# A change to a kernel

A Trainium2 kernel in raw Bass. Each change is traced through the code before it is run; then its result is given, and at the end why.

## The inputs

From the reference program:

~~~python
kernel_name = 'mk_xattn_seq_d1_seqx_r4_2f29ba'
~~~

The reference program's inputs, by name, type and shape:

~~~text
x: float32 [8, 256, 512]
ctx_2048: float32 [8, 256, 512]
L0_xattn_ln1_w: float32 [512]
L0_xattn_ln1_b: float32 [512]
L0_xattn_ln2_w: float32 [512]
L0_xattn_ln2_b: float32 [512]
L0_xattn_maa_x: float32 [512]
L0_xattn_maa_w1: float32 [512, 160]
L0_xattn_maa_w2: float32 [5, 32, 512]
L0_xattn_maa_stack: float32 [5, 512]
L0_xattn_time_decay: float32 [512]
L0_xattn_decay_w1: float32 [512, 64]
L0_xattn_decay_w2: float32 [64, 512]
L0_xattn_faaaa: float32 [32, 16]
L0_xattn_Wr: float32 [512, 512]
L0_xattn_Wk: float32 [512, 512]
L0_xattn_Wv: float32 [512, 512]
L0_xattn_Wg: float32 [512, 512]
L0_xattn_Wo: float32 [512, 512]
L0_xattn_gn_w: float32 [512]
L0_xattn_gn_b: float32 [512]
L0_xattn_ffn_maa_k: float32 [512]
L0_xattn_ffn_maa_r: float32 [512]
L0_xattn_ffn_Wk: float32 [512, 512]
L0_xattn_ffn_Wr: float32 [512, 512]
L0_xattn_ffn_Wv: float32 [512, 512]
~~~

## The kernel

This version passes the check below. Parts that the changes do not touch are left out, as marked.

~~~python
from contextlib import ExitStack
import numpy as np
import concourse.bass as bass
from concourse import mybir
ALU = mybir.AluOpType
ACT = mybir.ActivationFunctionType
AX = mybir.AxisListType
F32 = mybir.dt.float32
B, L, E, H = 8, 256, 512, 32
S = E // H
P = 128
C = E // P
T = L // P
# ... lines 14 to 16 left out
PAIRS = B // 2 - 1
# ... lines 18 to 26 stand in the diff
RG = 2
PER = P // (RG * CH)
ROOT = 12
ORDER = dict(
    tensor=dict(
        first="""
# ... lines 33 to 63 stand in the diff
            f_mix2 b_sq0 f_k b_sq1 b_gn f_mix3 f_v b_norm2 f_r b_fk f_mix4 b_fr""".split(),
        last="""
            b_vtok b_ktok b_decays b_kv0 b_kv1 b_rcopy b_exp b_g b_sq0 b_sq1 b_gn b_norm2 b_fk b_fr""".split()),
)
def spread(ap, axis, n):
    shape = list(ap.shape)
    shape[axis] = n
    return ap.broadcast_to(shape)
def wkv_kernel(nc, x, cols, s0, w1, w2a, w2b, dw1, dw2, wk, wv, wr, wg, wo, fk, fr, fv, ident, headmask, tokmask, out):
    with ExitStack() as ctx:
        def sb(name, shape):
            return ctx.enter_context(nc.sbuf_tensor(name, shape, F32))
        def sem(name):
            return ctx.enter_context(nc.semaphore(name))
        cols_s = sb("cols_s", [P, C, NCOLS])
        s0_s = sb("s0_s", [P, B, C, S])
# ... lines 80 to 86 stand in the diff
        dw1_s = sb("dw1_s", [P, C, DEC])
        dw2_s = sb("dw2_s", [DEC, E])
        big = {n: sb(n + "_s", [P, C, E]) for n in ("wk", "wv", "wr", "wg", "wo", "fk", "fr", "fv")}
# ... lines 90 to 93 left out
        xt = sb("xt", [P, 2, T, E])
        st1 = sb("st1", [P, T, 6])
# ... lines 96 to 102 stand in the diff
        thA = sb("thA", [P, L])
# ... lines 104 to 111 stand in the diff
        half = sb("half", [P, 4096])
        rsplit = sb("rsplit", [P, 2 * C * L + 2 * CH])
        kvs = sb("kvs", [P, S, C, NC])
# ... lines 115 to 118 left out
        gvar = sb("gvar", [P, T * H])
        gve = sb("gve", [P, T * H])
        grs = sb("grs", [P, T * H])
        cen = ktok
        x1 = tot[:, :].rearrange("p (t e) -> p t e", t=T)
        st2 = sb("st2", [P, T, 6])
# ... lines 125 to 131 stand in the diff
        xr = vexp[:, 1, :, :].rearrange("p t e -> p (t e)").rearrange("p (c l) -> p c l", c=C)
        kk = xk
        rr = vexp[:, 2, :, :]
        sq = rr
        yb = vexp[:, 3, :, :].rearrange("p t e -> p (t e)").rearrange("p (c l) -> p c l", c=C)
        sx2 = yb
# ... lines 138 to 158 stand in the diff
            "rs2_ready xhat2_ready xhat2T_ready xn2T_ready sx2_ready xk_ready xr_ready fr_ready rr_ready fk_ready "
            "relu_ready kk_ready fv_ready mul_ready out_ready stored").split()
        s_ = {n: sem(n) for n in names}
        def blocks(ap, m):
            return ap.rearrange("p (n two m) -> p n two m", two=2, m=m)
        def totals(m):
# ... lines 165 to 176 stand in the diff
        def chunk_states(bank, t, n, at):
            return bank.rearrange("p (t c n k) -> p t c n k", t=T, c=C, n=PER)[:, t, :, 0:n, at:at + S]
        block = ctx.enter_context(nc.Block())
        def walk(eng, steps, order):
            def run(front, back, order=order["main"]):
                for name in order:
                    which = {"f": front, "b": back}.get(name[0], front or back)
                    if which is not None:
                        steps[name](*which)
# ... lines 186 to 191 left out
        def last(b):
            return isinstance(b, int) and b == B - 1
        def first(b):
            return isinstance(b, int) and b == 0
        slot_read = (("projr_ready", 1), ("projg_ready", 1), ("lora_ready", 0), ("dec1_ready", 0), ("projk_ready", 0))
        @block.sync
        def _(sp):
# ... lines 199 to 206 left out
            sp.dma_start(dw1_s[:], dw1).then_inc(w_loaded["dw"], 16)
            sp.dma_start(dw2_s[:], dw2).then_inc(w_loaded["dw"], 16)
            load_x(1, 1)
            sp.dma_start(s0_s[:], s0).then_inc(w_loaded["s0"], 16)
            for n, src in (("wk", wk), ("wv", wv), ("wr", wr), ("wg", wg), ("wo", wo), ("fr", fr), ("fk", fk),
                           ("fv", fv)):
                sp.dma_start(big[n][:], src).then_inc(w_loaded[n], 16)
            def store(b):
                sp.wait_ge(s_["out_ready"], T * b + T)
                sp.dma_start(out[b].rearrange("(t p) e -> p t e", p=P), outt).then_inc(s_["stored"], 16)
# ... lines 217 to 231 stand in the diff
        @block.gpsimd
        def _(pool):
            nc.gpsimd.memset(half_s[:], -0.5).then_inc(half_ready, 1)
            nc.gpsimd.memset(eps_s[:], EPS).then_inc(half_ready, 1)
            nc.gpsimd.memset(rsplit[:], 0.0).then_inc(masks_ready, 1)
            nc.gpsimd.memset(dsh[:], 0.0).then_inc(masks_ready, 1)
            pool.wait_ge(half_ready, 2)
            def inverse_root(mv_ready, mv, ve, ve_ready, rs, rs_ready, b):
                pool.wait_ge(mv_ready, b + 1)
                nc.gpsimd.tensor_tensor(ve, mv, eps_s[:, 0:ve.shape[1]], ALU.add).then_inc(ve_ready, 1)
                pool.wait_ge(ve_ready, b + 1)
                nc.gpsimd.tensor_tensor(rs, ve, half_s[:, 0:ve.shape[1]], ALU.pow).then_inc(rs_ready, 1)
            def f_stats(b, par, n):
                inverse_root(s_["mv1_ready"], mv1[:, :, 1], ve1[:], s_["ve1_ready"], rs1[:], s_["rs1_ready"], b)
# ... lines 246 to 254 stand in the diff
                    return
# ... lines 256 to 259 left out
            def f_mix(j):
                def run(b, par, n):
                    if first(b):
                        return
                    pool.wait_ge(s_["mixe_ready"], NMIX * b + j + 1)
                    slot = xmix[:, j % 3]
                    nc.gpsimd.tensor_tensor(slot, slot, sx[:], ALU.mult).then_inc(s_["mixm_ready"], 1)
                    pool.wait_ge(s_["mixm_ready"], NMIX * b + j + 1)
# ... lines 268 to 308 stand in the diff
            def b_s0(b, par, n):
                pool.wait_ge(w_loaded["s0"], 16)
                if not first(b):
# ... lines 312 to 315 left out
            def b_wo(t):
                def run(b, par, n):
                    inverse_root(s_["mv2_ready"], mv2[:, t:t + 1, 1], ve2[:, t:t + 1], s_["ve2_ready"],
                                 rs2[:, t:t + 1], s_["rs2_ready"], T * b + t)
# ... lines 320 to 326 stand in the diff
        @block.tensor
        def _(pe):
            def transpose_tokens(dst, src, tiles=range(T)):
# ... lines 330 to 354 left out
            def f_norm(b, par, n):
# ... lines 356 to 362 left out
            def f_lora(b, par, n):
# ... lines 364 to 390 left out
            def f_dec1(b, par, n):
# ... lines 392 to 400 left out
            def f_dec2(b, par, n):
# ... lines 402 to 409 left out
                def run(b, par, n):
                    if c == 0:
                        loaded(weight)
                        pe.wait_ge(s_["mix_ready"], NMIX * b + j + 1)
                        pe.wait_ge(s_[read], b + 1)
                    ins = project(FB, big[weight], xmix[:, j % 3], [c])
                    if c == C - 1:
                        ins.then_inc(s_[done], 1)
                return run
            def b_g(c):
                def run(b, par, n):
                    if last(b):
                        pe.wait_ge(s_["ktok_ready"], b + 1)
# ... lines 423 to 449 stand in the diff
                pe.wait_ge(s_["v_ready"], b + 1)
                if not last(b):
                    pe.wait_ge(s_["th_ready"], 2 * b + 4)
                else:
                    pe.wait_ge(s_["r_ready"], b + 1)
                transpose_tokens(FB, vT[:, :]).then_inc(s_["vtokT_ready"], 1)
            def b_ktok(b, par, n):
                pe.wait_ge(s_["step_ready"], 4 * b + 4)
                pe.wait_ge(s_["vexp_ready"], b + 1)
                if not last(b):
                    pe.wait_ge(s_["dech_ready"], b + 2)
                transpose_tokens(FB, kT[:, :]).then_inc(s_["ktokT_ready"], 1)
            def b_kv(t):
# ... lines 463 to 469 stand in the diff
                                rows, at = slice(64 * r, 64 * r + 64), slice(c * P + 32 * g, c * P + 32 * g + 32)
                                ins = nc.tensor.matmul((BA, BB)[r][32 * g:32 * g + 32, t * E + c * P:t * E + c * P + P],
                                                       ktok[rows, t, at], vexp[rows, :, t, at], start=True, stop=True)
# ... lines 473 to 485 stand in the diff
                    pe.wait_ge(s_["expa_ready" if q == 0 else "expd_ready"], b + 1)
                    if q == 0:
                        pe.wait_ge(s_["step_ready"], 4 * b + 4)
                        pe.wait_ge(s_["rcopy_ready"], b + 1)
                    for t in range(T):
                        for c in range(2 * q, 2 * q + 2):
                            for two in range(2):
                                for g in range(P // 32):
                                    at = two * C * L + c * L + t * P + 32 * g
# ... lines 495 to 502 left out
                def run(b, par, n):
                    pe.wait_ge(s_["nrm_ready"], T * b + t + 1)
                    transpose_channels(BA, cen, [t]).then_inc(s_["nrmT_ready"], 1)
                return run
            def b_wo(t):
                def run(b, par, n):
                    loaded("wo")
                    pe.wait_ge(s_["y_ready"], b + 1)
                    project_tokens(BA, big["wo"], yb, [t]).then_inc(s_["wo_ready"], 1)
                return run
            def b_norm2(t):
                def run(b, par, n):
                    pe.wait_ge(s_["xhat2_ready"], T * b + t + 1)
                    transpose_channels(BB, xhat2, [t]).then_inc(s_["xhat2T_ready"], 1)
# ... lines 517 to 526 left out
                def run(b, par, n):
                    loaded("fv")
                    pe.wait_ge(s_["kk_ready"], b + 1)
                    if not last(b):
                        pe.wait_ge(s_["mixe_ready"], NMIX * (b + 2))
                    project_tokens(FA, big["fv"], kk, [t]).then_inc(s_["fv_ready"], 1)
                return run
            def warm(n):
                def run(b, par, _):
                    pe.wait_ge(c_loaded, 16 * 4)
                    if not first(b):
                        pe.wait_ge(s_["out_ready"], T * (B - 1))
                    for _ in range(n):
                        nc.tensor.matmul((BB if first(b) else FA)[:, 0:P], ident_s[:], hm_s[:], start=True, stop=True)
                return run
            steps = dict(f_norm=f_norm, f_lora=f_lora, f_dec1=f_dec1, f_dec2=f_dec2,
                         b_vtok=b_vtok, b_ktok=b_ktok, b_acc=b_acc, b_fk=b_fk, b_fr=b_fr)
# ... lines 544 to 557 left out
        def _(act):
            def col(i):
                return lambda c: cols_s[:, c, i:i + 1]
            def f_norm(b, par, n):
# ... lines 562 to 573 left out
            def f_lora(b, par, n):
# ... lines 575 to 577 left out
                nc.scalar.activation(thA[:], FB[:, 0:L], ACT.Tanh).then_inc(s_["th_ready"], 1)
                ins = nc.scalar.activation(thB[:], FB[0:LORA, 512:512 + L], ACT.Tanh)
                ins.then_inc(s_["th_ready"], 1)
            def f_dec1(b, par, n):
                act.wait_ge(s_["dec1_ready"], b + 1)
                nc.scalar.activation(dech[:], FB[0:DEC, 0:L], ACT.Tanh).then_inc(s_["dech_ready"], 1)
# ... lines 584 to 590 stand in the diff
                ins.then_inc(s_["wexp_ready"], 1)
                act.wait_ge(s_["wexp_ready"], b + 1)
                nc.scalar.activation(wT[:, :], wT[:, :], ACT.Exp, scale=-1.0).then_inc(s_["w_ready"], 1)
            def f_proj(done, dst, ready, used, per):
                def run(b, par, n):
                    act.wait_ge(s_[done], b + 1)
                    if not first(b):
                        act.wait_ge(s_[used], per * b)
                    nc.scalar.copy(dst[:, :], FB[:]).then_inc(s_[ready], 1)
                return run
# ... lines 601 to 613 left out
            def b_g(b, par, n):
# ... lines 615 to 618 left out
            def b_vtok(b, par, n):
# ... lines 620 to 623 left out
                for i in range(PER):
                    ins = nc.scalar.activation(vexp[:, i, :, :].rearrange("p t e -> p (t e)"), FB[:], ACT.Copy,
                                               scale=cm_s[:, i:i + 1])
                ins.then_inc(s_["vexp_ready"], 1)
            def b_rcopy(b, par, n):
                act.wait_ge(s_["step_ready"], 4 * b + 3)
                if not first(b):
                    act.wait_ge(s_["attT_ready"], T * b)
                src = rT[:, :].rearrange("p (q two s) -> p two q s", two=2, s=CH)
# ... lines 633 to 639 stand in the diff
            def b_ktok(b, par, n):
                act.wait_ge(s_["ktokT_ready"], b + 1)
                nc.scalar.copy(ktok[:, :, :].rearrange("p t e -> p (t e)"), FB[:]).then_inc(s_["ktok_ready"], 1)
            def b_kv(t):
                def run(b, par, n):
                    act.wait_ge(s_["kv_ready"], T * b + t + 1)
                    if t == 0 and not first(b):
                        act.wait_ge(s_["expd_ready"], b)
# ... lines 648 to 654 stand in the diff
                                                       scale=pm_s[:, off // S:off // S + 1])
                    ins.then_inc(s_["kvhalf_ready"], 1)
# ... lines 657 to 663 stand in the diff
                                               scale=hm_s[:, S * h:S * h + 1])
                ins.then_inc(s_["expa_ready"], 1)
            def b_sq(t):
                def run(b, par, n):
                    act.wait_ge(s_["cen_ready"], T * b + t + 1)
                    nc.scalar.activation(sq[:, t, :], cen[:, t, :], ACT.Square,
                                         scale=S ** -0.5).then_inc(s_["sq_ready"], 1)
# ... lines 671 to 677 left out
            def b_norm2(b, par, n):
                act.wait_ge(s_["xhat2T_ready"], T * b + T)
                nc.scalar.activation(xn2T[:, :, 0:1], cols_s[:, :, bass.ds(PREV_FFN + b, 1)], ACT.Copy)
                for c in range(C):
                    ins = nc.scalar.activation(xn2T[:, c, 1:L + 1], BB[:, c * L:(c + 1) * L], ACT.Identity,
                                               bias=col(LN2_B)(c), scale=col(LN2_W)(c))
                ins.then_inc(s_["xn2T_ready"], 1)
# ... lines 685 to 701 stand in the diff
            walk(act, steps, ORDER["scalar"])
        @block.vector
        def _(dve):
# ... lines 705 to 718 left out
            def f_stats(b, par, n):
                if first(b):
                    dve.wait_ge(c_loaded, 16 * 4)
                    nc.vector.tensor_reduce(pm_s[:], hm_s[:, :].rearrange("p (h two s) -> p two h s", two=2, s=S)[:, :, :, 0],
                                            AX.X, ALU.add).then_inc(masks_ready, 1)
                dve.wait_ge(x_loaded[par], 16 * n + 16)
                stats(xt[:, par], st1, s_["st1_ready"], mv1, s_["mv1_ready"], b)
# ... lines 726 to 732 stand in the diff
                    dve.wait_ge(c_loaded, 16 * 4)
# ... lines 734 to 737 left out
                if not first(b):
                    dve.wait_ge(s_["projv_ready"], b)
# ... lines 740 to 744 left out
            def f_mix(j):
                def run(b, par, n):
# ... lines 747 to 758 left out
                    for cs, ready in ((slice(0, C // 2), "mixm_ready"), (slice(C // 2, C), "mix_ready")):
                        slot = xmix[:, j % 3, cs, :]
                        nc.vector.tensor_tensor(slot, slot, xnT[:, cs, 1:L + 1], ALU.add).then_inc(s_[ready], 1)
                return run
            def b_gate(b, par, n):
# ... lines 764 to 771 left out
            def decay_receptances(m):
                r = blocks(rT[:, :], m)[:, :, 1, :]
                return nc.vector.tensor_tensor(r, r, spread(blocks(first_of(m), 1)[:, :, 0, :], 2, m), ALU.mult)
            def decay_totals(m):
# ... lines 776 to 782 stand in the diff
                        dve.wait_ge(s_["w_ready"], b + 1)
                        if not first(b):
                            dve.wait_ge(s_["out_ready"], T * b)
                    else:
                        dve.wait_ge(s_["step_ready"], 4 * b + m.bit_length() - 1)
                    if m < CH // 2:
                        decay_totals(m)
                        decay_keys(m)
                        decay_receptances(m).then_inc(s_["step_ready"], 1)
                        return
                    if first(b):
                        dve.wait_ge(masks_ready, 4)
# ... lines 795 to 798 left out
                    w = totals(m).rearrange("p (q two s) -> p two q s", two=2, s=2)[:, :, :, 0:1]
                    if not first(b):
                        dve.wait_ge(s_["attT_ready"], T * b)
# ... lines 802 to 837 stand in the diff
                new = kvs[:, :, :, 1:NC].rearrange("p d c n -> p (d c) n")
                nc.vector.tensor_tensor(new, new, kvodd[:, :, :, 1:NC].rearrange("p d c n -> p (d c) n"),
                                        ALU.add).then_inc(s_["kvs_ready"], 1)
            def b_scan(b, par, n):
                dve.wait_ge(s_["kvs_ready"], b + 1)
# ... lines 843 to 845 left out
                nc.vector.tensor_tensor_scan(flat, decays, flat, 0.0, ALU.mult, ALU.add).then_inc(s_["scan_ready"], 1)
            def b_exp(b, par, n):
                dve.wait_ge(s_["scan_ready"], b + 1)
                dve.wait_ge(s_["kv_ready"], T * b + T)
                for c in (2, 3):
                    src = kvs[:, :, c, :].rearrange("p d n -> p n d").unsqueeze(2)
# ... lines 852 to 875 left out
            def b_cen(t):
                hs = slice(t * H, (t + 1) * H)
                bank = BA[:, t * E:(t + 1) * E]
                def run(b, par, n):
                    dve.wait_ge(s_["attT_ready"], T * b + t + 1)
                    nc.vector.tensor_reduce(gsum[:, hs], heads(bank), AX.X, ALU.add).then_inc(s_["gsum_ready"], 1)
                    dve.wait_ge(s_["gsum_ready"], T * b + t + 1)
                    nc.vector.scalar_tensor_tensor(out=heads(cen[:, t, :]), in0=spread(gsum[:, hs].unsqueeze(2), 2, S),
                                                   scalar=-1.0 / S, in1=heads(bank), op0=ALU.mult,
                                                   op1=ALU.add).then_inc(s_["cen_ready"], 1)
                return run
            def b_var(t):
                def run(b, par, n):
                    dve.wait_ge(s_["sq_ready"], T * b + t + 1)
                    nc.vector.tensor_reduce(gvar[:, t * H:(t + 1) * H], heads(sq[:, t, :]), AX.X,
                                            ALU.add).then_inc(s_["gvar_ready"], 1)
# ... lines 892 to 896 left out
                def run(b, par, n):
                    cen3 = heads(cen[:, t, :])
                    nc.vector.tensor_tensor(cen3, cen3, spread(grs[:, t * H:(t + 1) * H].unsqueeze(2), 2, S),
                                            ALU.mult).then_inc(s_["nrm_ready"], 1)
# ... lines 901 to 908 left out
                def run(b, par, n):
                    dve.wait_ge(s_["wo_ready"], T * b + t + 1)
                    nc.vector.tensor_tensor(x1[:, t, :], BA[:, t * E:(t + 1) * E], xt[:, par, t, :],
                                            ALU.add).then_inc(s_["x1_ready"], 1)
                    dve.wait_ge(s_["x1_ready"], T * b + t + 1)
                    stats(x1, st2, s_["st2_ready"], mv2, s_["mv2_ready"], T * b + t, [t])
                return run
            def b_xhat2(t):
                def run(b, par, n):
                    dve.wait_ge(s_["rs2_ready"], T * b + t + 1)
                    norm(xhat2, x1, mv2, rs2, [t]).then_inc(s_["xhat2_ready"], 1)
# ... lines 920 to 931 left out
            def b_out(t):
                def run(b, par, n):
                    dve.wait_ge(s_["rr_ready"], b + 1)
                    dve.wait_ge(s_["fv_ready"], T * b + t + 1)
                    nc.vector.scalar_tensor_tensor(out=rr[:, t, :], in0=rr[:, t, :], scalar=1.0,
                                                   in1=FA[:, t * E:(t + 1) * E], op0=ALU.add,
                                                   op1=ALU.mult).then_inc(s_["mul_ready"], 1)
                    dve.wait_ge(s_["mul_ready"], T * b + t + 1)
                    nc.vector.scalar_tensor_tensor(out=outt[:, t, :], in0=rr[:, t, :], scalar=0.5, in1=x1[:, t, :],
                                                   op0=ALU.mult, op1=ALU.add).then_inc(s_["out_ready"], 1)
                return run
            steps = dict(f_stats=f_stats, f_norm=f_norm, f_xin=f_xin, b_gate=b_gate, b_root=b_root, b_gn=b_gn,
                         b_norm2=b_norm2, b_kv=b_kv, b_scan=b_scan, b_exp=b_exp)
            for t in range(T):
                steps.update({f"b_cen{t}": b_cen(t), f"b_var{t}": b_var(t), f"b_nrm{t}": b_nrm(t),
# ... lines 947 to 953 stand in the diff
# ... lines 954 to 956 left out
    ctx = a["ctx_2048"]
# ... lines 958 to 978 left out
    args = [nc.dram_tensor(k, v.shape, mybir.dt.from_np(v.dtype), kind="ExternalInput").ap()
            for k, v in arrays.items()]
    args.append(nc.dram_tensor("out", (B, L, E), F32, kind="ExternalOutput").ap())
# ... lines 982 to 984 left out
~~~

## The check

Each version is built for the chip and then run in the instruction-level simulator with its race detector on. The run must end, and the outputs must be finite and agree with the reference within bounds. A version can fail by a data race, a semaphore race, a deadlock, NaN or inf, wrong values, a read of memory that it has not written, or a refusal by the build. The simulator fills memory that was never written with NaN and refuses most reads of bytes that still belong to an earlier tile.

## Change 1, to the kernel above

~~~diff
--- before.py
+++ after.py
@@ -18,9 +18,11 @@
 (LN1_W, LN1_B, LN2_W, LN2_B, MAA_X, MAA_STACK, TIME_DECAY, FAAAA, GN_W, GN_B, FFN_MAA_K, FFN_MAA_R,
  PREV_ATT, PREV_FFN, NCOLS) = (0, 1, 2, 3, 4, 5, 10, 11, 12, 13, 14, 15, 16, 16 + B, 16 + 2 * B)
 MIXES = (1, 0, 2, 3, 4)
-DIRECT = ((0, 0, 4), (1, 0, 4), (2, 0, 4), (4, 0, 2), (4, 2, 2), (8, 0, 1), (8, 1, 1), (8, 2, 1), (8, 3, 1))
+DIRECT = (((0, 0, 0), (1, 0, 256)), ((2, 0, 0),), ((4, 0, 0),), ((8, 0, 0),), ((8, 1, 0),))
 ND = len(DIRECT)
-LAST_ODD = (ND - 2) // 2 * 2 + 1
+ADDS = (1, 2, 4, 8)
+NG = P // 32
+Q = L // NG
 LEVELS = (16, 32, 64, 128)
 CH = 16
 NC = L // CH
@@ -33,31 +35,28 @@
             warm6 f_norm warm14 warm4 f_lora f_m20 warm8 f_m21 f_dec1 f_dec2 warm2 f_m22 f_k0 f_k1 f_k2 f_k3
             f_m23 f_v0 f_v1 f_v2 f_v3 f_m24 f_r0 f_r1 f_r2 f_r3""".split(),
         main="""
-            b_g0 b_score0 b_g1 b_g2 b_score1 f_norm b_g3 b_score2 b_score3 b_score4 f_lora b_vtok f_m20 b_score5
-            b_score6 b_score7 f_m21 b_score8 f_dec1 b_ktok f_m22 b_kv0 b_kv1 f_dec2 f_k0 f_k1 f_k2 f_k3 b_acc
+            b_g0 b_score0 b_g1 b_g2 b_score1 f_norm b_g3 b_score2 b_score3 b_score4 f_lora b_vtok f_m20 f_m21 f_dec1 b_ktok f_m22 b_kv0 b_kv1 f_dec2 f_k0 f_k1 f_k2 f_k3 b_acc
             b_apply0 b_apply1 f_v0 f_v1 f_v2 b_gn0 b_gn1 f_m23 f_v3 b_wo0 b_wo1 f_m24 b_norm20 f_r0 b_norm21
             f_r1 f_r2 f_r3 b_fk b_fr b_fv0 b_fv1""".split(),
         last="""
-            b_score0 b_score1 warm14 b_score2 b_score3 warm8 b_score4 b_score5 b_vtok b_score6 b_score7 b_score8
-            b_ktok b_kv0 b_kv1 b_g0 b_g1 b_acc b_g2 warm20 b_g3 b_apply0 b_apply1 b_gn0 b_gn1 b_wo0 b_wo1
+            b_score0 b_score1 warm14 b_score2 b_score3 warm8 b_score4 b_vtok b_ktok b_kv0 b_kv1 b_g0 b_g1 b_acc b_g2 warm20 b_g3 b_apply0 b_apply1 b_gn0 b_gn1 b_wo0 b_wo1
             b_norm20 b_norm21 b_fk b_fr b_fv0 b_fv1""".split()),
     vector=dict(
         main="""
-            b_step1 f_stats f_norm b_step2 b_mul0 b_mul1 b_gate b_mul2 f_xin b_step4 f_mix0 b_red2 b_mul3 f_mix1
-            b_mul4 b_red3 b_red4 b_mul5 b_mul6 b_red5 b_red6 b_step8 f_mix2 b_mul7 b_mul8 b_red7 b_red8 b_kv
+            b_step1 f_stats f_norm b_step2 b_mul0 b_mul1 b_gate b_red1 f_xin b_step4 b_mul2 f_mix0 b_red2 b_step8 b_mul3 f_mix1
+            b_red3 b_mul4 b_red4 f_mix2 b_kv
             b_scan b_exp f_mix3 b_cen0 b_cen1 b_var0 b_var1 b_root b_nrm0 b_nrm1 b_gn b_wo0 b_xhat20 f_mix4
             b_wo1 b_xhat21 b_norm2 b_out0 b_out1""".split(),
         last="""
-            b_step1 b_mul0 b_mul1 b_step2 b_mul2 b_red2 b_step4 b_mul3 b_red3 b_mul4 b_red4 b_mul5 b_red5 b_mul6
-            b_mul7 b_step8 b_red6 b_mul8 b_red7 b_red8 b_kv b_scan b_exp b_gate b_cen0 b_cen1 b_var0 b_var1
+            b_step1 b_mul0 b_step2 b_mul1 b_red1 b_step4 b_mul2 b_red2 b_step8 b_mul3 b_red3 b_mul4 b_red4 b_kv b_scan b_exp b_gate b_cen0 b_cen1 b_var0 b_var1
             b_root b_nrm0 b_nrm1 b_gn b_wo0 b_xhat20 b_wo1 b_xhat21 b_norm2 b_out0 b_out1""".split()),
     gpsimd=dict(
         main="""
-            b_prod0 b_prod1 b_prod2 f_stats b_prod3 b_prod4 f_sx b_prod5 b_prod6 b_prod7 b_prod8 f_mix0 f_mix1
-            b_add1 b_add2 b_add3 b_s0 b_add4 b_add5 b_add6 b_add7 b_add8 f_mix2 f_mix3 b_wo0 b_wo1 f_mix4""".split(),
+            b_prod0 b_prod1 b_prod2 f_stats b_prod3 b_prod4 f_sx f_mix0 f_mix1
+            b_add1 b_add2 b_add3 b_s0 b_add4 f_mix2 f_mix3 b_wo0 b_wo1 f_mix4""".split(),
         last="""
-            b_prod0 b_prod1 b_prod2 b_prod3 b_prod4 b_prod5 b_prod6 b_prod7 b_add1 b_prod8 b_add2 b_add3 b_s0
-            b_add4 b_add5 b_add6 b_add7 b_add8 b_wo0 b_wo1""".split()),
+            b_prod0 b_prod1 b_prod2 b_prod3 b_prod4 b_add1 b_add2 b_add3 b_s0
+            b_add4 b_wo0 b_wo1""".split()),
     scalar=dict(
         main="""
             f_norm b_g f_lora f_mix0 b_rcopy b_vtok f_mix1 f_dec1 b_ktok b_decays b_kv0 b_kv1 f_dec2 b_exp
@@ -80,7 +79,6 @@
         ident_s = sb("ident_s", [P, P])
         hm_s = sb("hm_s", [P, P])
         tm_s = sb("tm_s", [P, 7])
-        u_s = sb("u_s", [P, C, P])
         w1_s = sb("w1_s", [P, C, NMIX * LORA])
         w2a_s = sb("w2a_s", [P, E])
         w2b_s = sb("w2b_s", [LORA, E])
@@ -96,7 +94,6 @@
         mv1 = sb("mv1", [P, T, 2])
         ve1 = sb("ve1", [P, T])
         rs1 = sb("rs1", [P, T])
-        xhat = sb("xhat", [P, T, E])
         xnT = sb("xnT", [P, C, L + 1])
         sx = sb("sx", [P, C, L])
         xmix = sb("xmix", [P, 3, C, L])
@@ -104,8 +101,10 @@
         thB = sb("thB", [LORA, L])
         dech = sb("dech", [DEC, L])
         rT, kT, vT, wT, gT = (sb(n, [P, C * L]) for n in ("rT", "kT", "vT", "wT", "gT"))
-        pp = sb("pp", [P, 3, 1024])
+        pp = sb("pp", [P, 2, 2048])
         acc = sb("acc", [P, C * L])
+        xhat = acc[:, :].rearrange("p (t e) -> p t e", t=T)
+        vp = sb("vp", [P, C * L])
         tot = sb("tot", [P, 1024])
         ktok = sb("ktok", [P, T, E])
         vexp = sb("vexp", [P, PER, T, E])
@@ -125,7 +124,7 @@
         mv2 = sb("mv2", [P, T, 2])
         ve2 = sb("ve2", [P, T])
         rs2 = sb("rs2", [P, T])
-        xn2T = half[:, 0:C * (L + 1)].rearrange("p (c l) -> p c l", c=C)
+        xn2T = half[:, 2048:2048 + C * (L + 1)].rearrange("p (c l) -> p c l", c=C)
         adds = half[:, 2048:4096]
         xhat2 = cen
         xk = vexp[:, 0, :, :].rearrange("p t e -> p (t e)").rearrange("p (c l) -> p c l", c=C)
@@ -138,21 +137,22 @@
         outt = vexp[:, 3, :, :]
         state = (half[:, :].rearrange("p (c n k) -> p c n k", c=2, n=NC),
                  vexp[:, :, :, :].rearrange("p q t e -> p (q t e)").rearrange("p (c n k) -> p c n k", c=2, n=NC))
-        kvodd = pp[:, 0, :].rearrange("p (d c n) -> p d c n", d=S, c=C)
-        decays = pp[:, 1, :]
-        FA, FB, BA, BB = (ctx.enter_context(nc.psum_tensor(n, [P, 1024], F32)) for n in ("FA", "FB", "BA", "BB"))
+        kvodd = pp[:, 0, 0:1024].rearrange("p (d c n) -> p d c n", d=S, c=C)
+        decays = pp[:, 0, 1024:2048]
+        FA, FB = (ctx.enter_context(nc.psum_tensor(n, [P, 1024], F32)) for n in ("FA", "FB"))
+        BAB = ctx.enter_context(nc.psum_tensor("BAB", [P, 2048], F32))
+        BA, BB = BAB[:, 0:1024], BAB[:, 1024:2048]
         c_loaded = sem("c_loaded")
         w_loaded = {n: sem(n + "_loaded") for n in
                     ("s0", "w1", "w2", "dw", "wk", "wv", "wr", "wg", "wo", "fk", "fr", "fv")}
         x_loaded = [sem("x_loaded0"), sem("x_loaded1")]
         half_ready = sem("half_ready")
         masks_ready = sem("masks_ready")
-        u_ready = sem("u_ready")
         names = (
             "st1_ready mv1_ready ve1_ready rs1_ready xhat_ready xhatT_ready xnT_ready sx_ready xin_ready lora_ready "
             "th_ready m2_ready mixe_ready mixm_ready mix_ready dech_ready dec1_ready dec2_ready wexp_ready w_ready "
             "k_ready v_ready r_ready gate_ready g_ready projk_ready projv_ready projr_ready projg_ready "
-            "p_ready score_ready q_ready qs_ready acc_ready step_ready rcopy_ready vtokT_ready vexp_ready ktokT_ready "
+            "vp_ready p_ready score_ready q_ready qs_ready acc_ready step_ready rcopy_ready vtokT_ready vexp_ready ktokT_ready "
             "ktok_ready kv_ready kvhalf_ready kvs_ready decays_ready s0_ready scan_ready expa_ready expd_ready accT_ready attT_ready "
             "gsum_ready cen_ready sq_ready gvar_ready "
             "root_ready nrm_ready nrmT_ready y1_ready y_ready wo_ready x1_ready st2_ready mv2_ready ve2_ready "
@@ -165,12 +165,10 @@
             at = sum(C * L // q for q in (2, 4, 8, 16, 32, 64, 128) if q < m)
             return tot[:, at:at + C * L // m]
         def added(i):
-            at = [0]
-            for m, _, n in DIRECT[1:]:
-                at.append(at[-1] + n * L // 2)
-            return adds[:, at[i - 1]:at[i]]
-        def product(i):
-            return wT[:, :] if i % 2 == 0 else half[:, 0:1024]
+            return adds[:, 512 * i:512 * i + 512]
+        product = half[:, 0:2048]
+        ru = half[:, 0:C * L]
+        groups = BAB[:, :].rearrange("p (g x) -> p g x", g=NG)
         def parities(at, n):
             v = rsplit[:, 0:2 * (C * L + CH)].rearrange("p (two x) -> p two x", two=2)[:, :, 0:C * L]
             return v.rearrange("p two (q s) -> p two q s", s=2 * CH)[:, :, :, at:at + n]
@@ -217,15 +215,29 @@
             def reload(b, par):
                 sp.wait_ge(s_["x1_ready"], T * (b - 1))
                 load_x(b, par)
+            def prime(b):
+                sp.wait_ge(s_["v_ready"], b + 1)
+                v = vT[:, :].rearrange("p (c l) -> p c l", c=C)
+                to = vp[:, :].rearrange("p (g c q) -> p g c q", g=NG, c=C)
+                for j in range(NG):
+                    for g in range(NG):
+                        sp.dma_start(to[32 * j:32 * j + 32, g], v[32 * g:32 * g + 32, :, Q * j:Q * j + Q]
+                                     ).then_inc(s_["vp_ready"], 16)
+            prime(0)
+            prime(1)
             reload(2, 0)
             store(0)
             with sp.Fori(0, PAIRS - 1) as j:
+                prime(2 * j + 2)
                 reload(2 * j + 3, 1)
                 store(2 * j + 1)
+                prime(2 * j + 3)
                 reload(2 * j + 4, 0)
                 store(2 * j + 2)
+            prime(B - 2)
             reload(B - 1, 1)
             store(B - 3)
+            prime(B - 1)
             store(B - 2)
             store(B - 1)
             sp.wait_ge(s_["stored"], 16 * B)
@@ -246,9 +258,6 @@
             def f_sx(b, par, n):
                 if first(b):
                     pool.wait_ge(c_loaded, 16 * 4)
-                    for c in range(C):
-                        nc.gpsimd.tensor_tensor(u_s[:, c, :], hm_s[:], spread(cols_s[:, c, FAAAA:FAAAA + 1], 1, P),
-                                                ALU.mult).then_inc(u_ready, 1)
                     heads = hm_s[:, :].rearrange("p (two n s) -> p two n s", two=RG, s=S)
                     nc.gpsimd.tensor_tensor(cm_s[:], heads[:, 0, :, 0], heads[:, 1, :, 0],
                                             ALU.add).then_inc(masks_ready, 1)
@@ -268,41 +277,44 @@
                     nc.gpsimd.tensor_tensor(slot, slot, xnT[:, :, 1:L + 1], ALU.add).then_inc(s_["mix_ready"], 1)
                 return run
             def b_prod(i):
-                m, c0, nc_ = DIRECT[i]
-                def run(b, par, n):
-                    r, k = rT[:, c0 * L:(c0 + nc_) * L], kT[:, c0 * L:(c0 + nc_) * L]
-                    if m == 0:
+                def run(b, par, n):
+                    if i == 0:
                         pool.wait_ge(s_["r_ready"], b + 1)
                         pool.wait_ge(s_["k_ready"], b + 1)
-                    elif m > 1 and c0 == 0:
-                        pool.wait_ge(s_["step_ready"], 4 * b + {2: 1, 4: 2, 8: 3}[m])
-                    if i >= 3 or not first(b):
-                        pool.wait_ge(s_["score_ready"], ND * b + i - 2)
-                    if i < 2 and not first(b):
-                        pool.wait_ge(s_["kvs_ready" if i == 0 else "scan_ready"], b)
-                    slot = pp[:, i % 3, :]
-                    if m == 0:
-                        ins = nc.gpsimd.tensor_tensor(slot, r, k, ALU.mult)
-                    elif m == 1:
-                        ins = nc.gpsimd.tensor_tensor(slot[:, 0:C * L // 2], blocks(r, 1)[:, :, 1, 0],
-                                                      blocks(k, 1)[:, :, 0, 0], ALU.mult)
+                    elif i < 4:
+                        pool.wait_ge(s_["step_ready"], 4 * b + i)
+                    if i >= 2 or not first(b):
+                        pool.wait_ge(s_["score_ready"], ND * b + i - 1)
+                    if i == 0 and not first(b):
+                        pool.wait_ge(s_["kvs_ready"], b)
+                        pool.wait_ge(s_["scan_ready"], b)
+                    at = 0
+                    for m, par2, _ in DIRECT[i]:
+                        if m == 0:
+                            ins = nc.gpsimd.tensor_tensor(pp[:, i % 2, 0:C * L], ru, kT[:, :], ALU.mult)
+                            at += C * L
+                        elif m == 1:
+                            ins = nc.gpsimd.tensor_tensor(pp[:, i % 2, at:at + C * L // 2], blocks(rT[:, :], 1)[:, :, 1, 0],
+                                                          blocks(kT[:, :], 1)[:, :, 0, 0], ALU.mult)
+                        else:
+                            r, k = blocks(rT[:, :], m)[:, :, 1, :], blocks(kT[:, :], m)[:, :, 0, :]
+                            if m == 8:
+                                r, k = (a.rearrange("p (n two) m -> p two n m", two=2)[:, par2] for a in (r, k))
+                            size = r.shape[1] * m * m
+                            ins = nc.gpsimd.tensor_tensor(
+                                pp[:, i % 2, 0:size].rearrange("p (n i j) -> p n i j", i=m, j=m),
+                                spread(r.unsqueeze(3), 3, m), spread(k.unsqueeze(2), 2, m), ALU.mult)
+                    ins.then_inc(s_["p_ready"], 1)
+                return run
+            def b_add(i):
+                m = ADDS[i]
+                def run(b, par, n):
+                    if m == 1:
+                        pool.wait_ge(s_["q_ready"], ND * b + 1)
                     else:
-                        ins = nc.gpsimd.tensor_tensor(
-                            slot.rearrange("p (n i j) -> p n i j", i=m, j=m),
-                            spread(blocks(r, m)[:, :, 1, :].unsqueeze(3), 3, m),
-                            spread(blocks(k, m)[:, :, 0, :].unsqueeze(2), 2, m), ALU.mult)
-                    ins.then_inc(s_["p_ready"], 1)
-                return run
-            def b_add(i):
-                m, c0, nc_ = DIRECT[i]
-                def run(b, par, n):
-                    if m == 1:
-                        pool.wait_ge(s_["q_ready"], ND * b + i + 1)
-                    else:
-                        pool.wait_ge(s_["qs_ready"], (ND - 2) * b + i - 1)
-                    if i > 1:
-                        pool.wait_ge(s_["acc_ready"], (ND - 1) * b + i - 1)
-                    a = blocks(acc[:, c0 * L:(c0 + nc_) * L], m)[:, :, 1, :]
+                        pool.wait_ge(s_["qs_ready"], (ND - 1) * b + (1, 2, 4)[i - 1])
+                        pool.wait_ge(s_["acc_ready"], len(ADDS) * b + i)
+                    a = blocks(acc[:, :], m)[:, :, 1, :]
                     nc.gpsimd.tensor_tensor(a, a, added(i).rearrange("p (n m) -> p n m", m=m),
                                             ALU.add).then_inc(s_["acc_ready"], 1)
                 return run
@@ -320,7 +332,7 @@
                 return run
             steps = dict(f_stats=f_stats, f_sx=f_sx, b_s0=b_s0)
             steps.update({f"b_wo{t}": b_wo(t) for t in range(T)})
-            steps.update({f"b_add{i}": b_add(i) for i in range(1, ND)})
+            steps.update({f"b_add{i + 1}": b_add(i) for i in range(len(ADDS))})
             steps.update({f"f_mix{j}": f_mix(j) for j in range(NMIX)})
             steps.update({f"b_prod{i}": b_prod(i) for i in range(ND)})
             walk(pool, steps, ORDER["gpsimd"])
@@ -423,27 +435,25 @@
                     proj("r_ready", 4, "wg", "projg_ready", c)(b, par, n)
                 return run
             def b_score(i):
-                m, c0, nc_ = DIRECT[i]
-                dst = BA if i % 2 == 0 else BB
-                def run(b, par, n):
+                def run(b, par, n):
+                    pe.wait_ge(masks_ready, 4)
                     pe.wait_ge(s_["p_ready"], ND * b + i + 1)
                     if i == 0:
-                        pe.wait_ge(u_ready, C)
                         pe.wait_ge(s_["rr_ready"], b)
-                    elif i == 1:
                         if not first(b):
                             pe.wait_ge(s_["relu_ready"], b)
                     else:
-                        pe.wait_ge(s_["q_ready"], ND * b + i - 1)
-                    slot = pp[:, i % 3, :]
-                    if m == 0:
-                        for c in range(C):
-                            ins = nc.tensor.matmul(dst[:, c * L:(c + 1) * L], u_s[:, c, :], slot[:, c * L:(c + 1) * L],
-                                                   start=True, stop=True)
-                    else:
-                        for h in range(1 if m == 1 else 2):
-                            ins = nc.tensor.matmul(dst[:, h * 512:(h + 1) * 512], hm_s[:],
-                                                   slot[:, h * 512:(h + 1) * 512], start=True, stop=True)
+                        pe.wait_ge(s_["q_ready"], ND * b + i)
+                    at = 0
+                    for m, _, to in DIRECT[i]:
+                        w = {0: Q, 1: Q // 2, 2: Q, 4: 2 * Q, 8: 2 * Q}[m]
+                        moving = pp[:, i % 2, at:at + C * NG * w].rearrange("p (c j w) -> p c j w", c=C, j=NG)
+                        at += C * NG * w
+                        for j in range(NG):
+                            for g in range(NG):
+                                rows = slice(32 * g, 32 * g + 32)
+                                ins = nc.tensor.matmul(groups[32 * j:32 * j + 32, g, to:to + C * w], hm_s[rows, rows],
+                                                       moving[rows, :, j, :], start=True, stop=True)
                     ins.then_inc(s_["score_ready"], 1)
                 return run
             def b_vtok(b, par, n):
@@ -463,7 +473,7 @@
                 def run(b, par, n):
                     pe.wait_ge(masks_ready, 4)
                     pe.wait_ge(s_["ktok_ready"], b + 1)
-                    pe.wait_ge(s_["q_ready"], ND * b + ND)
+                    pe.wait_ge(s_["q_ready"], ND * (b + 1))
                     for c in range(C):
                         for g in range(P // 32):
                             for r in range(RG):
@@ -473,13 +483,16 @@
                     ins.then_inc(s_["kv_ready"], 1)
                 return run
             def b_acc(b, par, n):
-                pe.wait_ge(s_["acc_ready"], (ND - 1) * (b + 1))
+                pe.wait_ge(s_["acc_ready"], len(ADDS) * (b + 1))
                 pe.wait_ge(s_["kvs_ready"], b + 1)
-                for t in range(T):
-                    for c in range(C):
-                        ins = nc.tensor.matmul(BA[:, t * E + c * P:t * E + (c + 1) * P],
-                                               acc[:, c * L + t * P:c * L + (t + 1) * P], ident_s[:],
-                                               start=(c == 0), stop=False, skip_group_check=True)
+                a = acc[:, :].rearrange("p (g c q) -> p g c q", g=NG, c=C)
+                for c in range(C):
+                    for g in range(NG):
+                        for j in (0, 2, 1, 3):
+                            t, rows, to = j // 2, slice(32 * j, 32 * j + 32), slice(Q * (j % 2), Q * (j % 2) + Q)
+                            at = t * E + c * P + 32 * g
+                            ins = nc.tensor.matmul(BA[to, at:at + 32], a[rows, g, c, :], ident_s[rows, rows],
+                                                   start=(c == 0 and g == 0), stop=False, skip_group_check=True)
                 ins.then_inc(s_["accT_ready"], 1)
             def b_apply(q):
                 def run(b, par, n):
@@ -584,7 +597,7 @@
             def f_dec2(b, par, n):
                 act.wait_ge(s_["dec2_ready"], b + 1)
                 if not first(b):
-                    act.wait_ge(s_["qs_ready"], (ND - 2) * b)
+                    act.wait_ge(s_["step_ready"], 4 * b - 3)
                 for c in range(C):
                     ins = nc.scalar.activation(wT[:, c * L:(c + 1) * L], FB[:, c * L:(c + 1) * L], ACT.Exp,
                                                bias=col(TIME_DECAY)(c))
@@ -633,7 +646,7 @@
                 nc.scalar.copy(parities(0, CH // 2), src[:, :, :, 0:CH // 2]).then_inc(s_["rcopy_ready"], 1)
             def b_decays(b, par, n):
                 act.wait_ge(s_["step_ready"], 4 * b + 4)
-                act.wait_ge(s_["score_ready"], ND * b + 8)
+                act.wait_ge(s_["score_ready"], ND * (b + 1))
                 nc.scalar.copy(decays.rearrange("p (d k) -> p d k", d=S),
                                spread(dsh[:, :, :].rearrange("p c n -> p (c n)").unsqueeze(1), 1, S)
                                ).then_inc(s_["decays_ready"], 1)
@@ -648,7 +661,7 @@
                     for r in range(RG):
                         at = t * (NC // T) + r * PER + 1
                         k = min(PER, NC - at)
-                        bank = (BA, BB)[r][:, :]
+                        bank = (BA, BB)[r]
                         for dst, off in ((kvs[:, :, :, :], 0), (kvodd, S)):
                             ins = nc.scalar.activation(dst[:, :, :, at:at + k].rearrange("p d c n -> p c n d"),
                                                        chunk_states(bank, t, k, off), ACT.Copy,
@@ -657,7 +670,7 @@
                 return run
             def b_exp(b, par, n):
                 act.wait_ge(s_["scan_ready"], b + 1)
-                act.wait_ge(s_["acc_ready"], (ND - 1) * (b + 1))
+                act.wait_ge(s_["acc_ready"], len(ADDS) * (b + 1))
                 src = kvs[:, :, 0:2, :].rearrange("p d c n -> p c n d")
                 for h in range(HP):
                     ins = nc.scalar.activation(state[0][:, :, :, S * h:S * h + S], src, ACT.Copy,
@@ -685,17 +698,28 @@
             def b_fk(b, par, n):
                 act.wait_ge(s_["fk_ready"], b + 1)
                 kf = kk.rearrange("p c l -> p (c l)")
-                nc.scalar.activation(kf, BB[:], ACT.Relu).then_inc(s_["relu_ready"], 1)
+                nc.scalar.activation(kf, BB, ACT.Relu).then_inc(s_["relu_ready"], 1)
                 act.wait_ge(s_["relu_ready"], b + 1)
                 nc.scalar.activation(kf, kf, ACT.Square).then_inc(s_["kk_ready"], 1)
             def b_fr(b, par, n):
                 act.wait_ge(s_["fr_ready"], b + 1)
-                nc.scalar.activation(rr.rearrange("p t e -> p (t e)"), BA[:], ACT.Tanh,
+                nc.scalar.activation(rr.rearrange("p t e -> p (t e)"), BA, ACT.Tanh,
                                      scale=0.5).then_inc(s_["rr_ready"], 1)
+            def f_v(b, par, n):
+                if not first(b):
+                    act.wait_ge(s_["vtokT_ready"], b)
+                f_proj("projv_ready", vT, "v_ready", "q_ready", ND)(b, par, n)
+            def f_r(b, par, n):
+                act.wait_ge(s_["projr_ready"], b + 1)
+                if not first(b):
+                    act.wait_ge(s_["attT_ready"], T * b)
+                for c in range(C):
+                    nc.scalar.activation(ru[:, c * L:(c + 1) * L], FB[:, c * L:(c + 1) * L], ACT.Copy, scale=col(FAAAA)(c))
+                f_proj("projr_ready", rT, "r_ready", "step_ready", 4)(b, par, n)
             steps = dict(f_norm=f_norm, f_lora=f_lora, f_dec1=f_dec1, f_dec2=f_dec2,
                          f_k=f_proj("projk_ready", kT, "k_ready", "ktokT_ready", 1),
-                         f_v=f_proj("projv_ready", vT, "v_ready", "q_ready", ND),
-                         f_r=f_proj("projr_ready", rT, "r_ready", "step_ready", 4), b_g=b_g,
+                         f_v=f_v,
+                         f_r=f_r, b_g=b_g,
                          b_vtok=b_vtok, b_rcopy=b_rcopy, b_decays=b_decays, b_ktok=b_ktok, b_kv0=b_kv(0), b_kv1=b_kv(1), b_exp=b_exp, b_sq0=b_sq(0), b_sq1=b_sq(1), b_gn=b_gn, b_norm2=b_norm2, b_fk=b_fk,
                          b_fr=b_fr)
             steps.update({f"f_mix{j}": f_mix(j) for j in range(NMIX)})
@@ -726,7 +750,7 @@
             def f_norm(b, par, n):
                 dve.wait_ge(s_["rs1_ready"], b + 1)
                 if not first(b):
-                    dve.wait_ge(s_["xhatT_ready"], b)
+                    dve.wait_ge(s_["accT_ready"], b - 1)
                 norm(xhat, xt[:, par], mv1, rs1).then_inc(s_["xhat_ready"], 1)
             def f_xin(b, par, n):
                 if first(b):
@@ -776,7 +800,7 @@
                 w = blocks(first_of(m), 1)
                 return nc.vector.tensor_tensor(totals(2 * m), w[:, :, 0, 0], w[:, :, 1, 0], ALU.mult)
             def b_step(m):
-                last = max(i for i, piece in enumerate(DIRECT) if piece[0] == m)
+                last = max(i for i, piece in enumerate(DIRECT) if piece[-1][0] == m)
                 def run(b, par, n):
                     dve.wait_ge(s_["p_ready"], ND * b + last + 1)
                     if m == 1:
@@ -802,36 +826,47 @@
                     nc.vector.tensor_tensor(parities(m, m), r, spread(w, 3, m), ALU.mult).then_inc(s_["step_ready"], 1)
                 return run
             def b_mul(i):
-                m, c0, nc_ = DIRECT[i]
-                src = BA if i % 2 == 0 else BB
-                def run(b, par, n):
-                    if m == 0:
-                        dve.wait_ge(s_["v_ready"], b + 1)
-                        dve.wait_ge(s_["score_ready"], ND * b + 1)
+                def run(b, par, n):
+                    dve.wait_ge(s_["score_ready"], ND * b + i + 1)
+                    v = vp[:, :]
+                    if i == 0:
+                        dve.wait_ge(s_["vp_ready"], 16 * NG * NG * (b + 1))
                         if not first(b):
                             dve.wait_ge(s_["attT_ready"], T * b)
-                        nc.vector.tensor_tensor(acc[:], src[:], vT[:, :], ALU.mult).then_inc(s_["q_ready"], 1)
+                        if not last(b):
+                            dve.wait_ge(s_["xhatT_ready"], b + 2)
+                        nc.vector.tensor_tensor(acc[:, :].rearrange("p (g x) -> p g x", g=NG), groups[:, :, 0:256],
+                                                v.rearrange("p (g x) -> p g x", g=NG), ALU.mult)
+                        v1 = blocks(v, 1)[:, :, 0, 0].rearrange("p (g x) -> p g x", g=NG)
+                        nc.vector.tensor_tensor(added(0).rearrange("p (g x) -> p g x", g=NG), groups[:, :, 256:384],
+                                                v1, ALU.mult).then_inc(s_["q_ready"], 1)
                         return
-                    v = blocks(vT[:, c0 * L:(c0 + nc_) * L], m)[:, :, 0, :]
-                    dve.wait_ge(s_["score_ready"], ND * b + i + 1)
-                    if m == 1:
-                        nc.vector.tensor_tensor(added(i), src[:, 0:512], v.rearrange("p n m -> p (n m)"),
-                                                ALU.mult).then_inc(s_["q_ready"], 1)
+                    m, par2, _ = DIRECT[i][0]
+                    v = blocks(v, m)[:, :, 0, :]
+                    if i == 1:
+                        for k in range(m):
+                            src = groups[:, :, 0:256].rearrange("p g (n i j) -> p g n i j", i=m, j=m)[:, :, :, k, :]
+                            dst = product[:, 0:1024].rearrange("p (g n i j) -> p g n i j", g=NG, i=m, j=m)[:, :, :, k, :]
+                            ins = nc.vector.tensor_tensor(dst, src, v.rearrange("p (g n) m -> p g n m", g=NG), ALU.mult)
+                        ins.then_inc(s_["q_ready"], 1)
                         return
-                    if i == 2:
-                        dve.wait_ge(s_["step_ready"], 4 * b + 1)
-                    elif i > 3:
-                        dve.wait_ge(s_["qs_ready"], (ND - 2) * b + i - 3)
-                    nc.vector.tensor_tensor(product(i).rearrange("p (n i j) -> p n i j", i=m, j=m),
-                                            src[:].rearrange("p (n i j) -> p n i j", i=m, j=m),
+                    if m == 8:
+                        v = v.rearrange("p (n two) m -> p two n m", two=2)[:, par2]
+                    dve.wait_ge(s_["qs_ready"], (ND - 1) * b + i - 1)
+                    nc.vector.tensor_tensor(product.rearrange("p (n i j) -> p n i j", i=m, j=m),
+                                            BAB[:, :].rearrange("p (n i j) -> p n i j", i=m, j=m),
                                             spread(v.unsqueeze(2), 2, m), ALU.mult).then_inc(s_["q_ready"], 1)
                 return run
             def b_red(i):
-                m = DIRECT[i][0]
+                m, par2, _ = DIRECT[i][0]
                 def run(b, par, n):
                     dve.wait_ge(s_["q_ready"], ND * b + i + 1)
-                    nc.vector.tensor_reduce(added(i), product(i).rearrange("p (n j) -> p n j", j=m), AX.X,
-                                            ALU.add).then_inc(s_["qs_ready"], 1)
+                    size = 1024 if m == 2 else 2048
+                    src = product[:, 0:size].rearrange("p (n i j) -> p n i j", i=m, j=m)
+                    to = added(ADDS.index(m))
+                    to = (to.rearrange("p (n two i) -> p two n i", two=2, i=m)[:, par2] if m == 8 else
+                          to.rearrange("p (n i) -> p n i", i=m))
+                    nc.vector.tensor_reduce(to, src, AX.X, ALU.add).then_inc(s_["qs_ready"], 1)
                 return run
             def b_kv(b, par, n):
                 dve.wait_ge(s_["kvhalf_ready"], T * b + T)
@@ -947,7 +982,7 @@
                               f"b_wo{t}": b_wo(t), f"b_xhat2{t}": b_xhat2(t), f"b_out{t}": b_out(t)})
             steps.update({f"f_mix{j}": f_mix(j) for j in range(NMIX)})
             steps.update({f"b_mul{i}": b_mul(i) for i in range(ND)})
-            steps.update({f"b_red{i}": b_red(i) for i in range(2, ND)})
+            steps.update({f"b_red{i}": b_red(i) for i in range(1, ND)})
             steps.update({f"b_step{m}": b_step(m) for m in (1, 2, 4, 8)})
             walk(dve, steps, ORDER["vector"])
 def kernel(**inputs):
~~~

### Trace

1. The diff, hunk by hunk.
 - Constants: DIRECT falls from 9 pieces to 5 (ND=5), with products m=0 and 1 joined. New are ADDS, NG=4 and Q=64.
 - ORDER: tensor, vector and gpsimd lists lose steps. The tensor prefix `b_g0 b_score0 b_g1 b_g2 b_score1 f_norm` stays.
 - SBUF: `u_s` and the own `xhat` buffer go. `xhat` becomes a view of `acc`, `pp` becomes 2 x 2048, `vp` is new. `xn2T` moves to half[2048:], `product` and `ru` lie in half[0:2048], `kvodd` and `decays` lie in pp[:,0].
 - PSUM: BA and BB become halves of BAB, 4 banks. Semaphores: `u_ready` goes, `vp_ready` comes.
 - sync: `prime(b)` issues 16 DMAs from vT to vp.
 - gpsimd: `b_prod`, `b_add` and their waits change.
 - tensor: `b_score` uses 32x32 tiles, `b_acc` uses tiles, and the count in `b_kv` is rewritten.
 - scalar: `f_dec2`, `b_decays`, `b_exp`, `f_v` and `f_r` get new waits, and `f_r` also writes `ru`.
 - vector: `f_norm` waits accT_ready; `b_step`, `b_mul` and `b_red` change.

2. Space. Added: pp +4096 B, vp +4096 B. Removed: u_s 2048 B, xhat 4096 B. Net +2048 B. The total is near the limit, so in bytes, taking LORA 32 and DEC 64 (their definitions are not printed):
 - cols 512, s0 2048, ident, hm and tm 1052, w1 and w2 6656, dw 3072, and eight weights 65536: 78876.
 - xt 8192, stats 80, xnT 4112, sx 4096, xmix 12288, thA, thB and dech 3072: 110716.
 - rT to gT 20480, pp 16384, acc, vp, tot and ktok 16384: 163964.
 - vexp 16384, half 16384, rsplit 8320, kvs 4096: 209148.
 - group statistics about 1024, st2 and its companions 80, dsh 256: about 210508.
 Usable is about 208 KiB. The rest is a few small tiles in lines left out, so it appears to fit. PSUM: 2+2+4 banks = 8, exactly full.

3. Are the new matmuls legal? For i=0 and m=0, w=64, so `groups[32j:32j+32, g, 0:256]`; for m=1, w=32, columns 256:384. For m=4, w=128, 512 columns, one bank. Row tile g writes only bank g, and column tile j starts at partition 32j. The Trainium skill's PSUM page forbids different row tiles in one bank at once; here each bank has one row tile. Closed. In `b_acc`, row tile j writes partitions 0 or 64 plus the next 32: j=0 and 1 share bank t but go to column tiles 0 and 64, different quadrants for `to`=0:64 (64 partitions). The order (0, 2, 1, 3) alternates banks. Not decisive.

4. Is vp safe? `prime(b)` waits v_ready b+1 and adds 16*16=256 per batch; mul0 waits `16 * NG * NG * (b + 1)`, a full count of every DMA issued so far. The next prime waits v_ready b+2, and `f_v` waits q_ready 5*(b+1) before it rewrites vT for batch b+1. All readers of vp are counted in q_ready, and mul0 had waited for the DMAs reading vT. Closed.

5. Waits of the first main trip, front batch 1 and back batch 0. Vector runs `b_step1 f_stats f_norm b_step2 b_mul0`; gpsimd runs `b_prod0 b_prod1 b_prod2 f_stats`.
 - prod0(0): waits r_ready 1 and k_ready 1, gives p_ready=1.
 - step1(0): `last` is the largest i with piece[-1][0]==1. DIRECT[0][-1] is (1,0,256), so last=0 and it waits p_ready 1. It passes, step_ready=1.
 - prod1(0): `pool.wait_ge(s_["step_ready"], 4 * b + i)` = 1, passes, p_ready=2. The score_ready clause is off, since i=1 and b is first.
 - prod2(0): waits step_ready 2. Who makes it 2? `b_step2`, through `decay_receptances(m).then_inc(s_["step_ready"], 1)`.

6. Can Vector reach b_step2? Before it stands `f_norm` for front batch 1, which opens with `dve.wait_ge(s_["rs1_ready"], b + 1)` = 2. rs1_ready is raised by the gpsimd `f_stats`, through `inverse_root(... s_["rs1_ready"], b)`, once per batch. Its `first` run gave 1. The second run, for batch 1, is listed after `b_prod2`. So:
 - gpsimd stands at prod2 until step_ready 2, from Vector's b_step2;
 - Vector stands at f_norm until rs1_ready 2, from gpsimd's f_stats behind prod2.
 Could another increment give step_ready 2? For b=0 only step1 has run, and each step adds 1; step4 waits step_ready 2 itself (m.bit_length()-1 = 2). Before the change index 2 was the m=2 piece and waited for step 1 only; now index 2 is m=4 and must wait for step 2, while its place in the list ahead of f_stats is kept. This is a cycle.

7. Is there a second cycle? mul0 waits `s_["xhatT_ready"], b + 2` = 2, because acc and xhat share bytes. The transposes of front batch 1 are PE's `f_norm` (body left out, but the old `f_norm` guard of xhatT_ready b implies one count per batch). PE lists it after `b_score1`, which now waits `s_["q_ready"], ND * b + i` = 1, made by mul0. PE waits for mul0 and mul0 waits for PE. That is also a cycle, which would hold even if the first were absent.

8. The xhat alias itself: Vector f_norm for batch F waits accT_ready F-1, which is b_acc(F-2) done, and mul0(F-1) waits for the transposes of F. The bytes are guarded; it is the order lists that do not fit the guards. `ru`: f_r waits attT_ready T*b before it overwrites half, and prod0 reads it after r_ready. mul1 writes product after score_ready 2, hence after prod0's read. No race there.

9. Weighing. The cycle of step 6 is met first, in the first main trip, on every schedule, because the lists fix the order on each engine. The cycle of step 7 backs it. Legality and space look sound as far as printed. The forecast is that the run stops with engines waiting on each other: gpsimd at b_prod2, Vector at f_norm.

Verdict before the run: it deadlocks (chance of passing: 2 in 100).

### Result

The version deadlocked.

~~~text
DeadlockException: Deadlock detected!
simulate(): machine quiescent with 46 timeline(s) still parked — deadlock:
  core 0 I-258: parked on SemWait { wait: SyncWait { sync_type: semaphore, id: 152, ant_name: Some("step_ready"), wait_mode: sem_ge_imm, wait_value: Some(2), wait_reg: None }, receive_overhead_ns: 8 }
  core 0 I-2990: parked on SemWait { wait: SyncWait { sync_type: semaphore, id: 122, ant_name: Some("xhatT_ready"), wait_mode: sem_ge_imm, wait_value: Some(2), wait_reg: None }, receive_overhead_ns: 8 }
  core 0 I-3604: parked on SemWait { wait: SyncWait { sync_type: semaphore, id: 120, ant_name: Some("rs1_ready"), wait_mode: sem_ge_imm, wait_value: Some(2), wait_reg: None }, receive_overhead_ns: 11 }
  core 0 I-796: parked on SemWait { wait: SyncWait { sync_type: semaphore, id: 149, ant_name: Some("q_ready"), wait_mode: sem_ge_imm, wait_value: Some(1), wait_reg: None }, receive_overhead_ns: 29 }
[cut]
~~~

## Trying a fix

Steps 6 and 7 found both cycles: `step_ready` 2 is gpsimd at `b_prod2`, `rs1_ready` 2 Vector at `f_norm`, `q_ready` 1 PE at `b_score1`; `xhatT_ready` 2 is likely scalar `f_norm`. The list is cut. The same slip leaves `f_sx` behind `b_prod3`, which needs `b_step4`, behind `f_xin`.

~~~diff
--- before.py
+++ after.py
@@ -36,5 +36,5 @@
             f_m23 f_v0 f_v1 f_v2 f_v3 f_m24 f_r0 f_r1 f_r2 f_r3""".split(),
         main="""
-            b_g0 b_score0 b_g1 b_g2 b_score1 f_norm b_g3 b_score2 b_score3 b_score4 f_lora b_vtok f_m20 f_m21 f_dec1 b_ktok f_m22 b_kv0 b_kv1 f_dec2 f_k0 f_k1 f_k2 f_k3 b_acc
+            b_g0 b_score0 b_g1 b_g2 f_norm b_score1 b_g3 b_score2 b_score3 b_score4 f_lora b_vtok f_m20 f_m21 f_dec1 b_ktok f_m22 b_kv0 b_kv1 f_dec2 f_k0 f_k1 f_k2 f_k3 b_acc
             b_apply0 b_apply1 f_v0 f_v1 f_v2 b_gn0 b_gn1 f_m23 f_v3 b_wo0 b_wo1 f_m24 b_norm20 f_r0 b_norm21
             f_r1 f_r2 f_r3 b_fk b_fr b_fv0 b_fv1""".split(),
@@ -53,5 +53,5 @@
     gpsimd=dict(
         main="""
-            b_prod0 b_prod1 b_prod2 f_stats b_prod3 b_prod4 f_sx f_mix0 f_mix1
+            b_prod0 b_prod1 f_stats b_prod2 f_sx b_prod3 b_prod4 f_mix0 f_mix1
             b_add1 b_add2 b_add3 b_s0 b_add4 f_mix2 f_mix3 b_wo0 b_wo1 f_mix4""".split(),
         last="""
~~~

`f_stats` now needs nothing past `b_step1`, PE's `f_norm` runs before the wait for `b_mul0`, and `f_sx` stands right behind `b_prod2`, fed by `b_step2`. No count or buffer changes. The risks are left-out waits: Vector's `f_mix0` stands before `b_mul3`, while PE's `f_m20` stands behind `b_score4`; it is likely idle after the first batch. A race hidden by the early stop is also possible. A pass is more likely than not. Chance of passing: 72 in 100.

The patched version passed the check.

The run confirms that the two reordered lists together end the deadlock without a race or wrong values; the patched version was not run on a chip. The patch cures the fault: no wait is weakened, and `xhat` stays in `acc`. It gives up listing `b_prod2` ahead of `f_stats` and `b_score1` ahead of `f_norm`. The `f_sx` move rests on a guess at left-out lines of Vector's `f_xin`, and no run tested it alone. The sentence that `f_stats` needs nothing past `b_step1` goes too far: gpsimd's `f_stats` waits on `mv1_ready`, which comes from Vector's `f_stats`, listed just after `b_step1` and ahead of `f_norm`. Likewise `b_prod2`, now ahead of `f_sx`, waits for `score_ready` 1 from PE's `b_score0` as well as for `b_step2`.

## Why change 1 failed

The rule is from the code: each engine runs its list in order, so a wait can be met only by an increment that does not itself stand behind that wait. Before the change, index 2 was the m=2 piece, which waited for step 1 only, `b_mul0` had no wait on xhatT_ready, since `xhat` had its own buffer, and `b_score1` had no wait on q_ready. A chip would hang too; the Trainium skill's debugging page lists unsatisfiable semaphore waits as a cause of hangs.

The trace in hindsight. Step 6 decided it, and step 7 holds as well: the message does not show `b_mul0`'s wait, which Vector never reached, but the ring is in the code. The patched version has neither ring.

Step 3 is loose in "writes partitions 0 or 64 plus the next 32": `to` is `slice(Q * (j % 2), Q * (j % 2) + Q)` with Q=64, so each product writes 64 partitions, as that step's own "(64 partitions)" says. The quadrants stay apart.

Step 2 assumed LORA and DEC and left small tiles open; the build's reaching the simulator settles that space sufficed. Step 7 rested on PE's left-out `f_norm` body for one count per batch.

To carry over. When a table of work pieces is shortened or renumbered but the per-engine order lists keep old positions, recompute each piece's wait value for every list, from the first main trip on, and check that its producer is not listed behind a wait that this engine must itself satisfy with a step listed behind that piece. Do the same for every wait that a change adds or raises, such as one added because two buffers now share bytes.
